# A change to a kernel

A Trainium2 kernel in raw Bass. Each change is traced through the code before it is run; then its result is given, and at the end why.

## The inputs

From the reference program:

~~~python
kernel_name = 'mk_decoder_preln_d1_seqx_r4_7b4e37'
~~~

The reference program's inputs, by name, type and shape:

~~~text
x: float32 [2, 512, 1024]
ctx_4096: float32 [2, 1024, 1024]
L0_attn_Wq: float32 [1024, 4096]
L0_attn_Wk: float32 [1024, 1024]
L0_attn_Wv: float32 [1024, 1024]
L0_attn_Wo: float32 [4096, 1024]
L0_xattn_x1_scale: float32 [1]
L0_xattn_x1_zp: float32 [1]
L0_xattn_x2_scale: float32 [1]
L0_xattn_x2_zp: float32 [1]
L0_ffn_A_w: float32 [512, 1024]
L0_ffn_B_w: float32 [1024, 512]
L0_ffn_Wq_w: float32 [16, 1024]
L0_ffn_keys: float32 [64, 16]
~~~

## The kernel

This version passes the check below. Parts that the changes do not touch are left out, as marked.

~~~python
from contextlib import ExitStack
import numpy as np
import concourse.bass as bass
from concourse import mybir
BACC = {"dynamic_dma_scratch_size": 2048}
P = 128
ALU = mybir.AluOpType
ACT = mybir.ActivationFunctionType
F32 = mybir.dt.float32
F32R = mybir.dt.float32r
BF16 = mybir.dt.bfloat16
HEAD = 128
# ... lines 13 to 32 left out
SUMS = {"S1": 1, "S3": 2, "S2": 3, "S4": 4}
# ... lines 34 to 49 left out
UNITS = 64
HALVES = 16
SEQ = ("P1", "P6", "P2", "P7", "P5", "P4", "P3")
NARROW_HEADS = ([("q", h) for h in range(4, 16, 2)] + [("k", 4)] + [("q", h) for h in range(16, 26, 2)] + [("k", 6)]
                + [("q", h) for h in range(26, 32, 2)])
NARROW = len(NARROW_HEADS)
JOBS = 7 * NARROW
# ... lines 57 to 59 left out
JOB_UNIT = [u for u, p in PLACES[:JOBS]]
LAST_JOB_UNIT = JOB_UNIT[-1]
SHORT = [u for u in range(2, LAST_JOB_UNIT + 1) if (u, 1) not in JOB_AT]
# ... lines 63 to 65 left out
PAIRS = 8
FIRST_STEPS = 2 * PAIRS
STEP_AT = {(u, p): 2 * n + p for n, u in enumerate(range(UNITS + 1 - PAIRS, UNITS + 1)) for p in (0, 1)}
EARLY = 2 * PAIRS + PAIRS // 2
WO_PIECES = [(n, q) for n in (0, 1, 3, 2) for q in range(PAIRS)]
O_STORES = {(0, 0): ("A00", "S2", "S3", "S4"), (1, 0): ("S1",), (0, 1): ("A01",), (1, 1): ("N11",)}
def build(nc, x, ctx_in, Wq, Wk, Wv, Wo, x1s, x1z, x2s, x2z, A_w, B_w, Wr, keys, cos_in, sin_in, out):
# ... lines 73 to 80 left out
    def hold(es, mark=""):
        def sb(name, shape, dt):
            return es.enter_context(nc.sbuf_tensor(name, shape, dt))
        def sem(name):
            return es.enter_context(nc.semaphore(mark + name))
        return sb, sem
    with ExitStack() as whole:
# ... lines 88 to 100 left out
        banks = whole.enter_context(nc.psum_tensor("banks", [P, 8, 512], F32))
        qk_dram = nc.dram_tensor("qk_dram", [GROUPS * (HPG + 1), NB, P, H], F32, kind="Internal").ap()
        v_dram = nc.dram_tensor("v_dram", [NB * S, GROUPS * HEAD], F32, kind="Internal").ap()
        o_dram = {n: nc.dram_tensor(f"o_{n}", [2 * PAIRS, P, H], F32, kind="Internal").ap()
                  for n in ("A00", "A01", "N11", "S1", "S2", "S3", "S4")}
# ... lines 106 to 159 left out
        with ExitStack() as es:
# ... lines 161 to 169 left out
            shared = (resid, ident, identb, stats, moments, rstd, lnw, mean_rstd, scal, calc, scl, one, raw,
                      a_rows, b_rows, q2, ctx_pairs, q1, row_sum, banks, KT, TT, TPB, H)
# ... lines 172 to 190 left out
def quant_constants(nc, scal, calc, D, link):
    S1, Z1, S2, Z2 = (scal[:, n:n + 1] for n in range(4))
    R1, R2, Z1M, Z2M, S12, COL, ROW, BOTH, T0, T1 = (calc[:, n:n + 1] for n in range(10))
    nc.vector.reciprocal(R1, S1)
    nc.vector.reciprocal(R2, S2)
    nc.vector.tensor_scalar(Z1M, Z1, -MIDDLE, None, ALU.add)
    nc.vector.tensor_scalar(Z2M, Z2, -MIDDLE, None, ALU.add)
    link(nc.vector.tensor_tensor(S12, S1, S2, ALU.mult))
# ... lines 199 to 216 left out
def attention(nc, held, es, x_t, Wq, Wk, Wv, Wo, cos_in, sin_in, quant_in, ctx_rows, qk_dram, v_dram, o_dram,
              A_w, B_w, pair_kept, proj, heads, narrow, outp, resid, ident, identb, stats, moments, rstd, lnw, mean_rstd, scal,
              calc, scl, one, raw, a_rows, b_rows, q2, ctx_pairs, q1, row_sum, banks, KT, TT, TPB, H):
# ... lines 220 to 229 left out
    score = banks[:, 0:3, :]
    turned = banks[:, 3:5, :]
    mixed = banks[:, 5, :]
# ... lines 233 to 259 left out
    job_done, job_p1, job_read, turn_made = sem("job_done"), sem("job_p1"), sem("job_read"), sem("turn_made")
    q_kept = [sem(f"q_kept{n}") for n in range(2)]
    s_added = {n: sem(f"added_{n}") for n in ("S1", "S2", "S3", "S4")}
# ... lines 263 to 267 left out
    step_done, out_read, wt_first, wt_sum = sem("step_done"), sem("out_read"), sem("wt_first"), sem("wt_sum")
# ... lines 269 to 271 left out
    def alpha(s, fb):
        return banks[:, (6 if s in (1, 2) else 0) + fb, :]
    def beta(fb):
        return banks[:, 2 + fb, :]
    def gamma(s, fb):
        return banks[:, (6 if s == LASTP else 4) + fb, :]
# ... lines 278 to 305 left out
    def fill_bank(f):
        return banks[:, 6 + f % 2 if f in (4, 5) else 2 + f % 4 if f < 24 else 2 + f % 2, :
# ... lines 308 to 318 left out
        kind, head = NARROW_HEADS[e]
        return (Wk, head, head) if kind == "k" else (Wq, head, GROUPS + head)
    def panel_of(kind, head):
        return NARROW_HEADS.index((kind, head - head % 2))
    def turning_job(u):
        return 7 * panel_of("q", 4 * (u // 8) + u % 4) + 5 + batch_of(u) if u >= 8 else None
    def steps_of(u):
        return [STEP_AT[u, p] for p in (0, 1) if (u, p) in STEP_AT]
    def job_bank(j):
        return banks[:, 6 + j % 2, :]
# ... lines 329 to 356 left out
    def step_bank(m, t):
        return banks[:, 4 * (m % 2) + t, :]
    def step_banks(m, tp):
        return banks[:, 4 * (m % 2) + 2 * tp:4 * (m % 2) + 2 * tp + 2, :]
# ... lines 361 to 369 left out
    def _(sp):
# ... lines 371 to 415 left out
        def keep_turned(j):
# ... lines 417 to 420 left out
            sp.wait_ge(turn_made, 2 * e + b + 1)
            for n, (x, y) in enumerate(((0, 1), (1, 0))):
                rows = slice(64 * n, 64 * n + 64)
                sp.dma_start(qk_dram[head + n, b, 64 * x:64 * x + 64], made_half(b, 0)[rows, :]).then_inc(q_kept[b], 16)
                sp.dma_start(qk_dram[head + n, b, 64 * y:64 * y + 64], made_half(b, 1)[rows, :]).then_inc(q_kept[b], 16)
# ... lines 426 to 448 left out
        def load_first(f):
# ... lines 450 to 452 left out
            if f < 2:
                sp.wait_ge(job_read, 6 * NARROW - 1 + f)
# ... lines 455 to 460 left out
        def load_step(s):
# ... lines 462 to 466 left out
            name = {"P2": "A01", "P3": "S4", "P6": "S2", "P7": "S3", "P5": "S1", "P4": "N11"}[OUT[m]]
            if q == 0 and name[0] == "S":
                sp.wait_ge(s_added[name], 16 * {"S1": 3, "S2": 7, "S3": 4, "S4": 10}[name])
            elif q == PAIRS - 2 and name in ("S1", "S2", "S4"):
                sp.wait_ge(s_added[name], 16 * {"S1": 4, "S2": 8, "S4": 12}[name])
# ... lines 472 to 515 left out
        for u in range(1, UNITS):
# ... lines 517 to 519 left out
            if u == LAST_JOB_UNIT:
                load_first(0)
            if u == LAST_JOB_UNIT + 1:
# ... lines 523 to 527 left out
            if u == LAST_JOB_UNIT + 1:
# ... lines 529 to 531 left out
            for j in jobs_of(u):
                if j % 7 == 6 and j // 7 + 2 < NARROW:
                    load_narrow(j // 7 + 2)
            if u == LAST_JOB_UNIT:
                load_first(1)
            if 2 <= u <= LAST_JOB_UNIT + 1:
# ... lines 538 to 544 left out
            if u > LAST_JOB_UNIT + 1:
# ... lines 546 to 581 left out
    def _(pool):
# ... lines 583 to 589 left out
        def w_low(n):
            s, p = ORDER[n]
            pool.wait_ge(w_hi, n + 1)
            nc.gpsimd.tensor_tensor(wring[:, 1, n % 3, :], factor(s, p), as32(wring[:, 0, n % 3, :]),
                                    ALU.subtract).then_inc(w_lo, 1)
        def weight_sum(s, name):
            use = 16 * (s // 2 + 1)
            if name == "S1":
# ... lines 598 to 600 left out
            elif name == "S3":
                nc.gpsimd.tensor_tensor(quarter(s, "A10"), quarter(s, "A00"), quarter(s, "A10"),
                                        ALU.subtract).then_inc(w_sum, 1)
            elif name == "S2":
                pool.wait_ge(w_sum, 4 * s + SUMS["S3"])
                nc.gpsimd.tensor_tensor(quarter(s, "A00"), ta[:], quarter(s, "A00"), ALU.subtract).then_inc(w_sum, 1)
            else:
                pool.wait_ge(w_sum, 4 * s + SUMS["S2"])
                nc.gpsimd.tensor_tensor(quarter(s, "A01"), quarter(s, "A01"), quarter(s, "A00"),
                                        ALU.subtract).then_inc(w_sum, 1)
        def t1(t):
            pool.wait_ge(t3_sum, TPB)
            nc.gpsimd.tensor_tensor(right(t, 0), right(t, 0), left(t, 0), ALU.subtract).then_inc(t_sum, 1)
        def t4(t):
            pool.wait_ge(t_sum, 2 * TPB)
            pool.wait_ge(fill_turned, TPB + t + 1)
            nc.gpsimd.tensor_tensor(left(t, 1), left(t, 1), left(t, 0), ALU.subtract).then_inc(t_sum, 1)
        def k_low(h):
            pool.wait_ge(kv_hi, 2 * h + 1)
            nc.gpsimd.tensor_tensor(kT[1][:, h % 2, :], kv_raw[:, 0, :], as32(kT[0][:, h % 2, :]),
                                    ALU.subtract).then_inc(kv_lo, 1)
        def v_low(h):
            pool.wait_ge(kv_hi, 2 * h + 2)
            nc.gpsimd.tensor_tensor(vv[1][:, h % 2, :, :], kv_raw[:, 1, :].rearrange("p (j c) -> p j c", c=HEAD),
                                    as32(vv[0][:, h % 2, :, :]), ALU.subtract).then_inc(kv_lo, 1)
        def q_low(u):
            pool.wait_ge(q_hi, u + 1)
            nc.gpsimd.tensor_tensor(qh[1][:, u % 2, :], q_raw[:, u % 2, :], as32(qh[0][:, u % 2, :]),
                                    ALU.subtract).then_inc(q_lo, 1)
        def narrow_low(j):
            pool.wait_ge(n_hi, j + 1)
            nc.gpsimd.tensor_tensor(split(n_ring(1, j)), n_factor(j), split(as32(n_ring(0, j))), ALU.subtract
                                    ).then_inc(n_lo, 1)
            if j % 7 == 0:
                e = j // 7
                pool.wait_ge(n_lo, j + 1)
                pool.wait_ge(n_sum, 4 * e + SUMS["S3"])
                nc.gpsimd.tensor_tensor(n_quarter(e, "A00"), split(n_ta[:]), n_quarter(e, "A00"),
                                        ALU.subtract).then_inc(n_sum, 1)
        def narrow_sums(j):
            e, use = j // 7, 16 * (j // 14 + 1)
            if j % 7 == 0:
                if e:
                    pool.wait_ge(n_lo, 7 * (e - 1) + SEQ.index("P5") + 1)
# ... lines 645 to 647 left out
                nc.gpsimd.tensor_tensor(n_quarter(e, "A10"), n_quarter(e, "A00"), n_quarter(e, "A10"),
                                        ALU.subtract).then_inc(n_sum, 1)
            elif j % 7 == 6:
                pool.wait_ge(n_sum, 4 * e + SUMS["S2"])
                nc.gpsimd.tensor_tensor(n_quarter(e, "A01"), n_quarter(e, "A01"), n_quarter(e, "A00"),
                                        ALU.subtract).then_inc(n_sum, 1)
        def turn_added(j):
# ... lines 655 to 659 left out
            if b:
                nc.gpsimd.tensor_tensor(x, q_made[:, 1, :], x, ALU.subtract)
                nc.gpsimd.tensor_tensor(y, y, q_made[:, 0, :], ALU.add).then_inc(turn_made, 1)
            else:
                nc.gpsimd.tensor_tensor(x, x, q_made[:, 0, :], ALU.subtract)
                nc.gpsimd.tensor_tensor(y, q_made[:, 1, :], y, ALU.add).then_inc(turn_made, 1)
        def accumulate(name, source, g, before):
            k = 4 * (g % 4)
            if before:
                pool.wait_ge(s_added[name], 16 * before)
            nc.gpsimd.dma_start(out=o_dram[name][k:k + 4].rearrange("k p c -> (k p) c"),
                                in_=o_dram[source][k:k + 4].rearrange("k p c -> (k p) c"),
                                accum_op=ALU.add, max_dma_last_dim=8192).then_inc(s_added[name], 16)
        def accumulate_negated(g, n):
            if n == 0:
# ... lines 675 to 681 stand in the diff
            for n in (8 * g + 2, 8 * g + 3):
                pool.wait_ge(o_kept[n % 2], o_count(n))
            accumulate("S4", "A01", g, 4 + 2 * (g - 4))
        def first_low(f):
            pool.wait_ge(fa_hi, f + 1)
            nc.gpsimd.tensor_tensor(oa[1][:, f % 2, :, 0:256], oraw[:, f % 2, :, 0:256],
                                    as32(oa[0][:, f % 2, :, 0:256]), ALU.subtract).then_inc(fa_lo, 1)
        pool.wait_ge(ln_out_v, 3)
        w_low(0)
        w_low(1)
        w_low(2)
        weight_sum(0, "S1")
        w_low(3)
        pool.wait_ge(ln_out_v, 5)
        weight_sum(0, "S3")
# ... lines 697 to 702 left out
        weight_sum(0, "S2")
        for n in range(5, len(ORDER)):
            s, p = ORDER[n]
            if s >= 2 and p == "P2":
                weight_sum(s, "S1")
            if s == 1 and p == "P6":
                weight_sum(s, "S1")
            if s >= 1 and p == "P6":
                weight_sum(s, "S3")
                weight_sum(s, "S2")
            if p == "P3":
                weight_sum(s, "S4")
            w_low(n)
        k_low(0)
        v_low(0)
        q_low(0)
        q_low(1)
        for j in jobs_of(1):
            narrow_sums(j)
# ... lines 722 to 727 stand in the diff
                narrow_low(j)
            for p in (1, 2):
                if (u - 1, p) in JOB_AT:
                    turn_added(JOB_AT[u - 1, p])
            for j in jobs_of(u + 1)[1:]:
                narrow_low(j)
            if u == LAST_JOB_UNIT:
# ... lines 735 to 741 stand in the diff
                    first_low(f)
            if u % 4 == 2:
                if (u, 0) in JOB_AT:
                    turn_added(JOB_AT[u, 0])
                if half_of(u) + 1 < HALVES:
                    k_low(half_of(u) + 1)
# ... lines 748 to 754 stand in the diff
        pool.wait_ge(pair_added, PAIRED // 2)
        nc.gpsimd.tensor_copy(identb, ident[:]).then_inc(ident_made, 1)
        nc.gpsimd.memset(one, 1.0).then_inc(one_made, 1)
        pool.wait_ge(step_done, 2)
        accumulate_plain(GROUPS - 1)
        accumulate_negated(GROUPS - 1, 0)
        pool.wait_ge(step_done, PAIRS + 2)
        accumulate_negated(GROUPS - 2, 1)
        pool.wait_ge(step_done, PAIRS + 5)
        accumulate_negated(GROUPS - 1, 1)
        pool.wait_ge(step_done, 2 * PAIRS + 2)
        accumulate_negated(GROUPS - 2, 2)
        pool.wait_ge(step_done, 3 * PAIRS)
        accumulate_negated(GROUPS - 1, 2)
    @block.scalar
    def _(act):
# ... lines 771 to 792 left out
        def w_high(n):
# ... lines 794 to 798 left out
            else:
                act.wait_ge(w_sum, 4 * s + SUMS[{"P6": "S2", "P7": "S3", "P5": "S1", "P3": "S4"}[p]])
# ... lines 801 to 816 left out
        def narrow_high(j):
# ... lines 818 to 821 left out
                act.wait_ge(p_done, done(LASTP, "P5", 1))
            else:
                act.wait_ge(job_done, j - 3)
            if p in ("P1", "P2", "P4"):
                act.wait_ge(n_in[e % 2][int(FACTOR[p][2])], 16 * (e // 2 + 1))
            else:
                act.wait_ge(n_sum, 4 * e + SUMS[{"P6": "S2", "P7": "S3", "P5": "S1", "P3": "S4"}[p]])
            nc.scalar.copy(split(n_ring(0, j)), n_factor(j)).then_inc(n_hi, 1)
        def keep_job(j):
            if SEQ[j % 7] == "P1":
                act.wait_ge(job_done, j + 1)
                nc.scalar.copy(n_p1[:], job_bank(j)).then_inc(job_p1, 1)
        def first_high(f):
            q = f % PAIRS
            act.wait_ge(o_in[f % 2], 16 * (f // 2 + 1))
# ... lines 837 to 843 stand in the diff
            nc.scalar.copy(oa[0][:, f % 2, :, 0:256], oraw[:, f % 2, :, 0:256]).then_inc(fa_hi, 1)
            act.wait_ge(w00_in[q // 4], 64)
            nc.scalar.copy(ob[0][:, f % 2, :, :], w00[:, 2 * q:2 * q + 2, :]).then_inc(fb_hi, 1)
        def keep_second_pass():
            act.wait_ge(first_done, FIRST_STEPS)
            for n in range(2):
                nc.scalar.copy(p1[:, 2 + n, :], banks[:, 6 + n, :]).then_inc(first_read, 1)
        def step_high(s):
            m, q = s // PAIRS, s % PAIRS
            act.wait_ge(o_in[s % 2], 16 * (FIRST_STEPS // 2 + s // 2 + 1))
            if s < 2:
                act.wait_ge(first_done, FIRST_STEPS - 1 + s)
            else:
                act.wait_ge(step_done, s - 1)
            nc.scalar.copy(oa[0][:, s % 2, :, :], oraw[:, s % 2, :, :]).then_inc(oa_hi, 1)
# ... lines 859 to 940 left out
        for u in range(UNITS):
# ... lines 942 to 948 left out
            if u == LAST_JOB_UNIT + 1:
# ... lines 950 to 962 left out
            if (u + 1, 0) in STEP_AT:
                first_high(STEP_AT[u + 1, 0])
            if (u, 0) in JOB_AT:
                keep_job(JOB_AT[u, 0])
            if (u + 1, 1) in STEP_AT and u > LAST_JOB_UNIT:
                first_high(STEP_AT[u + 1, 1])
# ... lines 969 to 990 left out
    def _(dve):
# ... lines 992 to 1005 left out
        def fill_low(f):
            dve.wait_ge(fill_hi, f + 1)
            nc.vector.tensor_tensor(fill_place(f, 1), fill_bank(f), as32(fill_place(f, 0)),
                                    ALU.subtract).then_inc(fill_lo, 1)
        def t3(t):
            dve.wait_ge(fill_turned, FILLED["P3"] - TPB + t + 1)
            nc.vector.tensor_tensor(right(t, 1), right(t, 1), right(t, 0), ALU.subtract).then_inc(t3_sum, 1)
# ... lines 1013 to 1083 left out
        def read_job(j):
# ... lines 1085 to 1104 left out
            elif p == "P4":
                if e:
                    dve.wait_ge(turn_made, 2 * e)
# ... lines 1108 to 1112 left out
            else:
                dve.wait_ge(job_read, 6 * e + 4)
                dve.wait_ge(turn_made, 2 * e + 1)
# ... lines 1116 to 1125 left out
        def probs_low(u):
            for c in range(3):
                sl = slice(chunk_at(u, c), chunk_at(u, c) + CHUNK_WIDTH[c])
                dve.wait_ge(pT_hi, 3 * u + c + 1)
                nc.vector.tensor_tensor(pT[1][:, sl], turned_chunk(turned, mixed, c), as32(pT[0][:, sl]),
                                        ALU.subtract).then_inc(pT_lo, 1)
# ... lines 1132 to 1149 left out
        def add_pair(u):
# ... lines 1151 to 1154 left out
            nc.vector.tensor_tensor(o_st[0][:, H - P:H], o_st[0][:, H - P:H], turned[:, 1, 0:P],
                                    ALU.subtract if batch_of(u) else ALU.add).then_inc(pair_added, 1)
        def first_weight_low(f):
            q = f % PAIRS
            dve.wait_ge(fb_hi, f + 1)
            nc.vector.tensor_tensor(ob[1][:, f % 2, :, :], w00[:, 2 * q:2 * q + 2, :], as32(ob[0][:, f % 2, :, :]),
                                    ALU.subtract).then_inc(fb_lo, 1)
        def keep_first_pass():
            dve.wait_ge(first_done, PAIRS)
            for n in range(2):
                nc.vector.tensor_copy(p1[:, n, :], banks[:, 6 + n, :]).then_inc(first_read, 1)
        def step_low(s):
            m, q = s // PAIRS, s % PAIRS
            dve.wait_ge(oa_hi, s + 1)
            nc.vector.tensor_tensor(oa[1][:, s % 2, :, :], oraw[:, s % 2, :, :], as32(oa[0][:, s % 2, :, :]),
                                    ALU.subtract).then_inc(oa_lo, 1)
            dve.wait_ge(ob_hi, s + 1)
            nc.vector.tensor_tensor(ob[1][:, s % 2, :, :], out_factor(m, q), as32(ob[0][:, s % 2, :, :]),
                                    ALU.subtract).then_inc(ob_lo, 1)
        def wt(m, q):
            b00, b10, b11, b01 = (w00[:, 2 * q:2 * q + 2, :], w10[:, 2 * q:2 * q + 2, :], w11[:, 2 * q:2 * q + 2, :],
                                  w01_pair(q))
            if m == 0:
                dve.wait_ge(w01_in[q // 4], 64)
                nc.vector.tensor_tensor(b01, b01, b00, ALU.subtract).then_inc(wt_first, 1)
            elif m == 1:
                dve.wait_ge(wt_first, q + 1)
                nc.vector.tensor_tensor(b11, b11, b01, ALU.subtract).then_inc(wt_sum, 1)
            elif m == 2:
                dve.wait_ge(wt_sum, q + 1)
                nc.vector.tensor_tensor(b00, b11, b00, ALU.subtract).then_inc(wt_sum, 1)
            else:
                nc.vector.tensor_tensor(b10, b10, b11, ALU.subtract).then_inc(wt_sum, 1)
        def rows(b, half, tp):
            t = TPB * b + 2 * tp
            return resid[:, t:t + 2, half * 512:half * 512 + 512]
        def p1_pair(tp):
            return p1[:, 2 * tp:2 * tp + 2, :]
        def read_banks(m):
            p = OUT[m]
            dve.wait_ge(step_done, PAIRS * (m + 1))
            for tp in range(2):
                b = step_banks(m, tp)
                if p == "P2":
                    dve.wait_ge(first_read, 4)
                    for t in (2 * tp, 2 * tp + 1):
                        dve.wait_ge(x_in[t], 32)
                    nc.vector.tensor_tensor(rows(0, 0, tp), b, rows(0, 0, tp), ALU.add).then_inc(out_read, 1)
                elif p == "P3":
                    nc.vector.tensor_tensor(rows(0, 1, tp), b, rows(0, 1, tp), ALU.add).then_inc(out_read, 1)
                elif p == "P6":
# ... lines 1206 to 1214 stand in the diff
            for tp in range(2):
                if p == "P2":
                    link(nc.vector.tensor_tensor(rows(0, 0, tp), p1_pair(tp), rows(0, 0, tp), ALU.add))
                elif p == "P6":
                    link(nc.vector.tensor_tensor(rows(0, 1, tp), p1_pair(tp), rows(0, 1, tp), ALU.add))
        def add_copy(tp, half):
            dve.wait_ge(out_read, 2 * OUT.index("P7") + 2)
            for t in (2 * tp, 2 * tp + 1):
                dve.wait_ge(x_in[TPB + t], 32)
            link(nc.vector.tensor_tensor(rows(1, half, tp), p1_pair(tp), rows(1, half, tp), ALU.add))
        def quant_ctx(n):
            dve.wait_ge(c_scaled, n + 1)
            nc.vector.tensor_scalar(raw[:, n % 2, :], raw[:, n % 2, :], 255.0, MAGIC, ALU.min, ALU.add
                                    ).then_inc(c_rounded, 1)
        def pair_ctx(q):
            dve.wait_ge(c_quant, 2 * q + 2)
            nc.vector.tensor_tensor(ctx_pairs[:, q, :], q2[:, 2 * q, :], q2[:, 2 * q + 1, :], ALU.add)
# ... lines 1232 to 1289 left out
                break
            c11(s, 0)
            c11(s, 1)
            if s in TURNED:
                c11_turn(s, 0)
                c11_turn(s, 1)
            c01(s, 0)
            c01(s, 1)
            if s == 1:
                dve.wait_ge(scal_in, 64)
                quant_constants(nc, scal, calc, D, link)
        c11(LASTP, 0)
        dve.wait_ge(mask_made, 1)
        for u in range(UNITS):
            if u > 0:
# ... lines 1305 to 1311 stand in the diff
            if u == 0:
                c11(LASTP, 1)
            if u == 1:
                c01(LASTP, 1)
            if u in SHORT:
                normalise(u)
            if (u - 1, 2) in JOB_AT:
# ... lines 1319 to 1325 stand in the diff
            if 0 < u <= PAIRED and u % 2 == 0:
                add_pair(u - 1)
            if u == 0:
                c01(LASTP, 0)
            if (u, 0) in JOB_AT:
                read_job(JOB_AT[u, 0])
            if (u, 2) in JOB_AT:
                read_job(JOB_AT[u, 1])
            if (u, 1) in STEP_AT and STEP_AT[u, 1] == PAIRS - 1:
                keep_first_pass()
            if (u + 1, 0) in STEP_AT:
                first_weight_low(STEP_AT[u + 1, 0])
        probs_low(UNITS - 1)
        first_weight_low(FIRST_STEPS - 1)
        for s in range(STEPS):
            m, q = s // PAIRS, s % PAIRS
            step_low(s)
            if 4 <= s < 4 + PAIRS:
                wt(0, s - 4)
            if 1 <= m < 4:
# ... lines 1346 to 1362 stand in the diff
        round_rows(nc, raw[:, 0, :], q1[:, 0, :], row_sum[:, 0:1], link)
    @block.tensor
    def _(pe):
        pe.wait_ge(ident_made, 1)
        def fill(f):
            p, t = FILLS[f]
            if p in ("P1", "P2"):
                pe.wait_ge(ln_out_v if SCALED[t][0] == "v" else ln_out_a, SCALED[t][1])
                src = left(t, 0 if p == "P1" else 1)
            elif p == "P3":
                pe.wait_ge(ln_out_v if SCALED[TPB + t][0] == "v" else ln_out_a, SCALED[TPB + t][1])
                src = right(t, 1)
            elif p == "P7":
                pe.wait_ge(t3_sum, t + 1)
# ... lines 1377 to 1505 left out
        def first_step(f):
# ... lines 1507 to 1509 left out
            if f == 0:
                pe.wait_ge(job_read, 6 * NARROW)
            if f == PAIRS:
                pe.wait_ge(first_read, 2)
            for k in range(2):
                for n in range(2):
                    for i, (a, c) in enumerate(PASSES):
                        ins = nc.tensor.matmul(banks[:, 6 + n, :], oa[a][:, f % 2, k, n * P:(n + 1) * P],
# ... lines 1518 to 1520 left out
        def place(u, n):
            if (u, n) in JOB_AT:
                job(JOB_AT[u, n])
            if (u, n) in STEP_AT:
                first_step(STEP_AT[u, n])
        def step(s):
# ... lines 1527 to 1535 left out
            if q == 0 and m >= 2:
                pe.wait_ge(out_read, 2 * (m - 1))
# ... lines 1538 to 1543 left out
            ins.then_inc(step_done, 1)
        for n in range(WARM):
            nc.tensor.transpose(banks[:, 7, 0:P], ident[:], ident[:])
# ... lines 1547 to 1581 left out
        pe.wait_ge(out_read, 10)
# ... lines 1583 to 1588 left out
def mix_and_experts(nc, held, es, out_t, Wr, keys, bT, resid, ident, identb, stats, moments, rstd, lnw, mean_rstd,
                    scal, calc, scl, one, raw, a_rows, b_rows, q2, ctx_pairs, q1, row_sum, banks, KT, TT, TPB, H):
# ... lines 1591 to 1605 left out
    keysT = sb("keysT", [ROUTER, EXPERTS], F32)
    v1 = raw
    q1T = sb("q1T", [P, 2, KT, P], BF16)
    part = sb("part", [P, 2, 512], F32)
    norm = sb("norm", [P, D], F32)
    xe = [sb(f"xe_{n}", [P, KT, P], F32R) for n in ("hi", "lo")]
    zg = sb("zg", [P, N], F32)
    zT = [sb(f"zT_{n}", [P, NT, P], F32R) for n in ("hi", "lo")]
    seen = sb("seen", [P, EXPERTS], F32)
    left = sb("left", [P, 2, EXPERTS], F32)
    weight = sb("weight", [P, 3, EXPERTS], F32)
    top = sb("top", [P, 2, 8], F32)
    peak = sb("peak", [P, 3], F32)
    pb = [banks[:, 0, :], banks[:, 1, :]]
    HALF = (EXPERTS + N) // 2
# ... lines 1621 to 1627 stand in the diff
    dve_link = sem("dve_link_e")
    v_scaled, v_quant, q_turned, q_copied = sem("v_scaled"), sem("v_quant"), sem("q_turned"), sem("q_copied")
    q_moved = sem("q_moved")
    f_turned, f_hi, f_lo = sem("f_turned"), sem("f_hi"), sem("f_lo")
    p_done = sem("p_done")
    sum_done, col_done = sem("sum_done"), sem("col_done")
    last_read = sem("last_read")
    row_done = sem("row_done")
    col_added = sem("col_added")
    var2, root2, scl2 = sem("var2"), sem("root2"), sem("scl2")
    m_read, m_added = sem("m_read"), sem("m_added")
    var3, root3, scale3 = sem("var3"), sem("root3"), sem("scale3")
    n_done = sem("n_done")
    mT_done, mT_hi, mT_lo = sem("mT_done"), sem("mT_hi"), sem("mT_lo")
    s_read = sem("s_read")
    z_done, z_gated = sem("z_done"), sem("z_gated")
    peak_done, exp_done = sem("peak_done"), sem("exp_done_e")
# ... lines 1645 to 1651 stand in the diff
        if i + AHEAD < TT:
            pb_order += [("mul", 2 * (i + AHEAD)), ("mul", 2 * (i + AHEAD) + 1)]
        if i == 0:
            lb_order += [("b", f) for f in range(6)]
        if i >= 1:
            lb_order += [("z", i - 1)]
            pb_order += [("out", 2 * (i - 1)), ("out", 2 * (i - 1) + 1)]
        if i == 1:
            lb_order += [("b", f) for f in range(6, 8)]
        if i + 1 < TT:
            lb_order += [("x", 2 * i + 2), ("x", 2 * i + 3)]
    lb_order += [("z", TT - 1)]
    pb_order += [("out", 2 * TT - 2), ("out", 2 * TT - 1)]
    LB = {f: n for n, f in enumerate(lb_order)}
    in_lb = [f for f in lb_order if f[0] != "z"]
    IN_LB = {f: n for n, f in enumerate(in_lb)}
    PB = {f: n for n, f in enumerate(pb_order)}
    def target(kind, f):
        if kind == "x":
            return [x[:, 4 * (f % 2):4 * (f % 2) + 4, :] for x in xe]
        if kind == "a":
            return [x[:, 4 * (f % 2):4 * (f % 2) + 4, (f // 2) * P:(f // 2 + 1) * P] for x in aT]
        if kind == "b":
# ... lines 1675 to 1681 stand in the diff
        sp.dma_start(kraw[:], keys).then_inc(k_in, 16)
        sp.dma_start(rraw[:], Wr).then_inc(r_in, 16)
        def move_turned(t):
            sp.wait_ge(v_quant, t)
            sp.wait_ge(p_done, PB["mul", 2 * (t - 2) + 1] + 1)
            if t > BY_PE:
                sp.wait_ge(q_moved, 16 * (t - BY_PE))
            sp.dma_start(q1T[:, t % 2, :, :], q1[:, t % 2, :], transpose=True).then_inc(q_moved, 16)
        move_turned(BY_PE)
        for t in range(TT - 1):
            if t + 4 < TT:
                move_turned(t + 4)
            sp.wait_ge(o_added, 2 * t + 2)
            sp.dma_start(out_t[t], resid[:, t, :]).then_inc(stored, 16)
        for half in range(2):
# ... lines 1697 to 1710 left out
    def _(act):
# ... lines 1712 to 1722 left out
        def copy_turned(t):
            act.wait_ge(q_turned, t + 1)
            if t == 2:
                act.wait_ge(p_done, PB["mul", 2 * (t - 2) + 1] + 1)
            nc.scalar.copy(q1T[:, t % 2, :, :], qb).then_inc(q_copied, 1)
        def high(kind, f):
            act.wait_ge(f_turned, LB[kind, f] + 1)
            if kind == "x" and f >= 2:
                act.wait_ge(z_done, f // 2)
            if kind == "z" and f >= 1:
                act.wait_ge(p_done, PB["out", 2 * f - 1] + 1)
            if kind == "k":
                nc.scalar.copy(keysT[:], filled(kind, f)[0:ROUTER, 0, 0:EXPERTS]).then_inc(f_hi, 1)
            else:
                nc.scalar.copy(target(kind, f)[0], filled(kind, f)).then_inc(f_hi, 1)
# ... lines 1738 to 1749 left out
        def normalise(t):
            act.wait_ge(scale3, t + 1)
            if t >= 1:
                act.wait_ge(f_turned, LB["x", 2 * t - 1] + 1)
            nc.scalar.activation(norm[:], resid[:, t, :], ACT.Identity, bias=mean_rstd[:, t:t + 1],
                                 scale=rstd[:, t:t + 1]).then_inc(n_done, 1)
        def column_term(n):
            act.wait_ge(sum_done, n + 1)
            nc.scalar.activation(colterm[:, n // 2, (n % 2) * 512:(n % 2) * 512 + 512], banks[:, n, :],
                                 ACT.Identity, bias=BOTH, scale=COL).then_inc(col_done, 1)
        def exponentials(t):
            act.wait_ge(peak_done, t + 1)
            nc.scalar.activation(weight[:, 0, :], seen[:], ACT.Exp, bias=peak[:, 0:1]).then_inc(exp_done, 1)
        def highs(kind, fills):
            for f in fills:
                high(kind, f)
        column_term(0)
        column_term(1)
        copy_turned(0)
# ... lines 1769 to 1779 stand in the diff
        high("a", 4)
        read_product(1)
        act.wait_ge(mT_done, 1)
        nc.scalar.copy(mT[0], mb.rearrange("p (k e) -> p k e", e=EXPERTS)).then_inc(mT_hi, 1)
        highs("a", range(5, 8))
        copy_turned(2)
        highs("x", range(2))
        highs("b", range(2))
        late_root(0)
        root(1)
        highs("b", range(2, 4))
        read_product(2)
        normalise(1)
        highs("b", range(4, 6))
        exponentials(0)
        highs("x", (2, 3))
        high("z", 0)
        root(2)
        normalise(2)
        highs("b", range(6, 8))
# ... lines 1800 to 1802 left out
        highs("x", (4, 5))
        read_product(4)
        root(3)
        high("z", 1)
        normalise(3)
        scale_tile(5)
        for i in range(2, TT):
# ... lines 1810 to 1815 left out
            if i > 2:
                high("z", i - 1)
# ... lines 1818 to 1822 left out
            if i + 1 < TT:
                highs("x", (2 * i + 2, 2 * i + 3))
            if i + 2 < TT:
                normalise(i + 2)
        high("z", TT - 1)
    @block.vector
    def _(dve):
# ... lines 1830 to 1852 left out
        def low(kind, f):
            dve.wait_ge(f_hi, LB[kind, f] + 1)
            if kind == "k":
                dve.wait_ge(f_lo, LB[kind, f])
                dve.sem_inc(f_lo, 1)
                return
            h, l = target(kind, f)
            nc.vector.tensor_tensor(l, filled(kind, f), h.bitcast(F32), ALU.subtract).then_inc(f_lo, 1)
# ... lines 1861 to 1879 left out
        def gate(t):
# ... lines 1881 to 1893 left out
            if t >= 1:
                dve.wait_ge(f_turned, LB["z", t - 1] + 1)
# ... lines 1896 to 1898 left out
                    zg[:, lo * RANK:hi * RANK].rearrange("p (e r) -> p e r", r=RANK),
                    bank[:, at:at + n * RANK].rearrange("p (e r) -> p e r", r=RANK),
                    weight[:, 2, lo:hi].unsqueeze(2).to_broadcast([P, n, RANK]), ALU.mult)
            ins.then_inc(z_gated, 1)
        def add_out(t, half):
            sl = slice(half * 512, half * 512 + 512)
            n = PB["out", 2 * t + half]
            dve.wait_ge(p_done, n + 1)
            nc.vector.tensor_tensor(resid[:, t, sl], pb[n % 2], resid[:, t, sl], ALU.add).then_inc(o_added, 1)
        def lows(kind, fills):
            for f in fills:
                low(kind, f)
        for n in (1, 0):
            ts = slice(TPB + 2 * n, TPB + 2 * n + 2)
# ... lines 1913 to 1927 stand in the diff
        low("a", 5)
        dve.wait_ge(mT_hi, 1)
        nc.vector.tensor_tensor(mT[1], mb.rearrange("p (k e) -> p k e", e=EXPERTS), mT[0].bitcast(F32),
                                ALU.subtract).then_inc(mT_lo, 1)
        lows("a", range(6, 8))
        lows("x", range(2))
        late_stats(TPB + 1)
        add_product(1)
        product_stats(1)
        row_term(2)
        lows("b", range(2))
        scale_of(1)
        quantise(3)
        lows("b", range(2, 4))
        add_product(2)
        lows("b", range(4, 6))
        gate(0)
        lows("x", (2, 3))
        product_stats(2)
        low("z", 0)
# ... lines 1948 to 1950 left out
        lows("b", range(6, 8))
# ... lines 1952 to 1956 left out
        lows("x", (4, 5))
# ... lines 1958 to 1962 left out
        low("z", 1)
        for i in range(2, TT):
            if 2 < i < TT - AHEAD:
                add_product(i + AHEAD)
            if i > 2:
                low("z", i - 1)
# ... lines 1969 to 1977 left out
            if i + 1 < TT:
                lows("x", (2 * i + 2, 2 * i + 3))
# ... lines 1980 to 1984 left out
        low("z", TT - 1)
        add_out(TT - 1, 0)
        add_out(TT - 1, 1)
    @block.tensor
    def _(pe):
        def pb_free(kind, f):
            n = PB[kind, f] - 2
            if n < 0:
                return
            was = pb_order[n][0]
            pe.wait_ge({"mul": m_read, "out": o_added}[was], sum(x[0] == was for x in pb_order[:n + 1]))
        def turn_fill(kind, f):
            b = filled(kind, f)
            if kind == "a" and f < 2:
                pe.wait_ge(last_read, 2)
# ... lines 2000 to 2007 stand in the diff
                blocks = [(b[:, k, :], norm[:, (4 * (f % 2) + k) * P:(4 * (f % 2) + k + 1) * P]) for k in range(4)]
            elif kind == "a":
                blocks = [(b[:, k, :], a_rows[:, f // 2, (4 * (f % 2) + k) * P:(4 * (f % 2) + k + 1) * P])
                          for k in range(4)]
            elif kind == "b":
                blocks = [(b[:, j, :], b_rows[:, f, j * P:(j + 1) * P]) for j in range(NT)]
            elif kind == "k":
                pe.wait_ge(k_in, 16)
                blocks = [(b[0:ROUTER, 0, 0:EXPERTS], kraw[:])]
            else:
                pe.wait_ge(z_gated, f + 1)
                blocks = [(b[:, j, :], zg[:, j * P:(j + 1) * P]) for j in range(NT)]
            for dst, src in blocks:
                rows = src.shape[0]
                ins = nc.tensor.transpose(dst, src, ident[0:rows, 0:rows])
            ins.then_inc(f_turned, 1)
        def turn_quantised(t):
            if t == 0:
                pe.wait_ge(last_read, 1)
            if t >= 1:
                pe.wait_ge(v_quant, t)
                pe.wait_ge(q_copied, t)
            for k in range(KT):
                ins = nc.tensor.transpose(qb[:, k, :], q1[:, t % 2, k * P:(k + 1) * P], identb[:])
            ins.then_inc(q_turned, 1)
        def multiply(t):
            if t < BY_PE:
                pe.wait_ge(q_copied, t + 1)
            else:
                pe.wait_ge(q_moved, 16 * (t - BY_PE + 1))
            if t == 0:
                pe.wait_ge(col_done, 2)
            for half in range(2):
                pb_free("mul", 2 * t + half)
                for k in range(KT):
                    ins = nc.tensor.matmul(pb[PB["mul", 2 * t + half] % 2], q1T[:, t % 2, k, :],
                                           q2[:, (t // TPB) * KT + k, half * 512:half * 512 + 512],
                                           start=(k == 0), stop=(k == KT - 1))
                ins.then_inc(p_done, 1)
        def router_matrix():
            pe.wait_ge(r_in, 16)
            pe.wait_ge(f_hi, LB["k", 0] + 1)
# ... lines 2050 to 2054 left out
        def hidden(t, ks):
            if ks[0] == 0:
                pe.wait_ge(f_lo, LB["x", 2 * t + 1] + 1)
# ... lines 2058 to 2068 left out
        def expand_last():
            t = TT - 1
            pe.wait_ge(f_hi, LB["z", t] + 1)
            for half in range(2):
# ... lines 2073 to 2078 left out
                if half == 0:
                    pe.wait_ge(f_lo, LB["z", t] + 1)
# ... lines 2081 to 2084 left out
        def expand(t, halves):
# ... lines 2086 to 2088 left out
            pe.wait_ge(f_lo, (LB["z", t] if t else LB["b", KT - 1]) + 1)
# ... lines 2090 to 2094 left out
                                               bT[c][:, j, half * 512:half * 512 + 512],
                                               start=(j == 0 and p == 0), stop=(j == NT - 1 and p == 2))
                ins.then_inc(p_done, 1)
        def turn_fills(kind, fills):
            for f in fills:
                turn_fill(kind, f)
        def column_sum(n):
            for k in range(KT // 2):
                ins = nc.tensor.matmul(banks[:, n, :], one[:],
                                       ctx_pairs[:, (n // 2) * (KT // 2) + k, (n % 2) * 512:(n % 2) * 512 + 512],
                                       start=(k == 0), stop=(k == KT // 2 - 1))
            ins.then_inc(sum_done, 1)
        column_sum(0)
        column_sum(1)
        turn_quantised(0)
# ... lines 2110 to 2119 stand in the diff
        turn_fills("a", range(5, 7))
        turn_quantised(2)
        turn_fill("a", 7)
        turn_fills("x", range(2))
        for i in range(TT):
            if i + AHEAD < TT:
                multiply(i + AHEAD)
            if i == 0:
                turn_fills("b", range(2))
            if i >= 1:
                turn_fill("z", i - 1)
            hidden(i, range(0, KT // 2))
            if i == 0:
                turn_fills("b", range(2, 4))
            if i == 1:
                turn_fills("b", range(6, 8))
            hidden(i, range(KT // 2, KT))
            if i == 0:
                turn_fills("b", range(4, 6))
            if i + 1 < TT:
                turn_fills("x", (2 * i + 2, 2 * i + 3))
# ... lines 2141 to 2144 left out
        turn_fill("z", TT - 1)
# ... lines 2146 to 2169 left out
~~~

## The check

Each version is built for the chip and then run in the instruction-level simulator with its race detector on. The run must end, and the outputs must be finite and agree with the reference within bounds. A version can fail by a data race, a semaphore race, a deadlock, NaN or inf, wrong values, a read of memory that it has not written, or a refusal by the build. The simulator fills memory that was never written with NaN and refuses most reads of bytes that still belong to an earlier tile.

## Change 1, to the kernel above

~~~diff
--- before.py
+++ after.py
@@ -675,7 +675,7 @@
                 for v in (8 * g + 6, 8 * g + 7):
                     pool.wait_ge(o_kept[v % 2], o_count(v))
             if g < 4:
-                accumulate(("S2", "S3", "S4")[n], "S1", g, g)
+                accumulate(("S4", "S2", "S3")[n], "S1", g, g)
             else:
                 accumulate(("S4", "S2", "S1")[n], "N11", g, (4 + 2 * (g - 4) + 1, g, g - 4)[n])
         def accumulate_plain(g):
@@ -722,6 +722,8 @@
         for u in range(UNITS):
             if (u - 1, 0) in JOB_AT and u - 1 < LAST_JOB_UNIT and u % 4 != 3:
                 turn_added(JOB_AT[u - 1, 0])
+            if u == LAST_JOB_UNIT + 1:
+                first_low(1)
             if u >= 1 and u + 1 < UNITS:
                 q_low(u + 1)
             for j in jobs_of(u + 1)[:1]:
@@ -735,7 +737,7 @@
                 first_low(0)
                 turn_added(JOBS - 1)
             elif u == LAST_JOB_UNIT + 1:
-                for f in range(1, 4):
+                for f in range(2, 4):
                     first_low(f)
             else:
                 for f in steps_of(u + 1):
@@ -748,7 +750,9 @@
                     v_low(half_of(u) + 1)
             for j in jobs_of(u + 2):
                 narrow_sums(j)
-            if 2 <= u % 8 <= (4 if u < 56 else 2) and u >= 8:
+            if 8 <= u < 40 and 4 <= u % 8 <= 6:
+                accumulate_negated(u // 8 - 1, u % 8 - 4)
+            if 2 <= u % 8 <= (4 if u < 56 else 2) and u >= 40:
                 accumulate_negated(u // 8 - 1, u % 8 - 2)
             if u % 8 == 6 and 32 <= u < 56:
                 accumulate_plain(u // 8)
@@ -837,7 +841,6 @@
             if f == 0:
                 act.wait_ge(job_done, JOBS)
             if f == 1:
-                act.wait_ge(turn_made, 2 * NARROW)
                 act.wait_ge(q_kept[0], 64 * NARROW)
             if f >= 2:
                 act.wait_ge(first_done, f - 1)
@@ -1206,9 +1209,11 @@
                     nc.vector.tensor_tensor(p1_pair(tp), p1_pair(tp), b, ALU.subtract).then_inc(out_read, 1)
                 elif p == "P7":
                     nc.vector.tensor_tensor(p1_pair(tp), p1_pair(tp), b, ALU.add).then_inc(out_read, 1)
-                else:
-                    nc.vector.tensor_tensor(rows(1, 1, tp), rows(1, 1, tp), b, ALU.subtract)
-                    nc.vector.tensor_tensor(rows(0, 1, tp), rows(0, 1, tp), b, ALU.subtract).then_inc(out_read, 1)
+        def read_banks_twice(m, tp):
+            dve.wait_ge(step_done, PAIRS * (m + 1))
+            b = step_banks(m, tp)
+            nc.vector.tensor_tensor(rows(1, 1, tp), rows(1, 1, tp), b, ALU.subtract)
+            nc.vector.tensor_tensor(rows(0, 1, tp), rows(0, 1, tp), b, ALU.subtract).then_inc(out_read, 1)
         def add_copies(m):
             p = OUT[m]
             dve.wait_ge(out_read, 2 * m + 2)
@@ -1305,7 +1310,7 @@
                 if u == 1:
                     dve.wait_ge(st[0], 16 * (TILES - 8) // 4)
                     dve.wait_ge(st[1], 16 * (TILES - 8) // 4)
-                if (u, 1) in STEP_AT and u > LAST_JOB_UNIT + 1:
+                if u == LAST_JOB_UNIT + 3:
                     first_weight_low(STEP_AT[u, 1])
                 probs_low(u - 1)
             peaks(u)
@@ -1319,7 +1324,7 @@
                 read_job(JOB_AT[u - 1, 2])
             elif (u - 1, 1) in JOB_AT:
                 read_job(JOB_AT[u - 1, 1])
-            if u == LAST_JOB_UNIT + 1:
+            if (u, 1) in STEP_AT and u != LAST_JOB_UNIT + 3:
                 first_weight_low(STEP_AT[u, 1])
             if u not in SHORT:
                 normalise(u)
@@ -1346,17 +1351,21 @@
                 wt(m, q)
             elif m >= 4:
                 quant_ctx(s - 4 * PAIRS)
-            if m == 5 and q < PAIRS - 1:
-                pair_ctx(q)
-            if m >= 1 and q == (6 if m == 1 else 1):
+            if m == 5 and q >= 2:
+                pair_ctx(q - 2)
+            if m == 5 and 1 <= q <= 2:
+                read_banks_twice(4, q - 1)
+            if 1 <= m < 5 and q == (6 if m == 1 else 1):
                 read_banks(m - 1)
-            if m >= 1 and q == (7 if m == 1 else 2):
+            if 1 <= m < 5 and q == (7 if m == 1 else 2):
                 add_copies(m - 1)
             if m == 4 and 3 <= q < 7:
                 add_copy((q - 3) // 2, (q - 3) % 2)
             if m == 5 and 3 <= q < 3 + TPB:
                 row_stats(nc, resid, stats, moments, q - 3, link)
         row_scale_in(nc, moments, lnw, slice(0, TPB), var_ready)
+        pair_ctx(PAIRS - 2)
+        dve.wait_ge(out_read, 10)
         quant_rows(0)
         pair_ctx(PAIRS - 1)
         dve.wait_ge(c_scaled, 2 * KT + 1)
@@ -1621,7 +1630,7 @@
     EXPERTS_A = (HALF - EXPERTS) // RANK
     hb = [banks[:, 2, :], banks[:, 3, :]]
     mb = hb[0]
-    lb = [banks[:, n, :].rearrange("p (k c) -> p k c", c=P) for n in (4, 5)]
+    lb = [banks[:, n, :].rearrange("p (k c) -> p k c", c=P) for n in (4, 5, 7)]
     zb = banks[:, 6, :].rearrange("p (k c) -> p k c", c=P)
     qb = banks[:, 6, :].bitcast(BF16).rearrange("p (k c) -> p k c", c=P)
     r_in, k_in = sem("r_in"), sem("k_in")
@@ -1645,7 +1654,7 @@
     o_added, stored = sem("o_added"), sem("stored")
     Z1, S12 = scal[:, 1:2], calc[:, 4:5]
     COL, ROW, BOTH = (calc[:, n:n + 1] for n in (5, 6, 7))
-    lb_order = [("a", 0), ("a", 1), ("k", 0)] + [("a", f) for f in range(2, 8)]
+    lb_order = [("a", f) for f in range(4)] + [("k", 0)] + [("a", f) for f in range(4, 8)]
     pb_order = [("mul", m) for m in range(2 * AHEAD)]
     lb_order += [("x", 0), ("x", 1)]
     for i in range(TT):
@@ -1675,7 +1684,7 @@
             return [x[:, :, f * P:(f + 1) * P] for x in bT]
         return [x[:] for x in zT]
     def filled(kind, f):
-        return zb if kind == "z" else lb[IN_LB[kind, f] % 2]
+        return zb if kind == "z" else lb[IN_LB[kind, f] % 3]
     block = es.enter_context(nc.Block())
     @block.sync
     def _(sp):
@@ -1769,11 +1778,12 @@
         column_term(2)
         column_term(3)
         highs("a", range(2))
-        high("k", 0)
+        copy_turned(1)
+        high("a", 2)
         scale_tile(2)
         read_product(0)
-        copy_turned(1)
-        highs("a", range(2, 4))
+        high("a", 3)
+        high("k", 0)
         scale_tile(3)
         root(0)
         normalise(0)
@@ -1913,15 +1923,14 @@
             nc.vector.tensor_tensor(resid[:, ts, 0:512], resid[:, ts, 0:512], banks[:, 4 + 2 * n:6 + 2 * n, :],
                                     ALU.subtract).then_inc(last_read, 1)
         quantise(1)
-        lows("a", range(2))
-        low("k", 0)
         row_term(0)
         late_stats(TPB)
+        lows("a", range(3))
         add_product(0)
         product_stats(0)
-        low("a", 2)
+        low("a", 3)
+        low("k", 0)
         scale_of(0)
-        low("a", 3)
         row_term(1)
         quantise(2)
         low("a", 4)
@@ -2000,8 +2009,8 @@
             if kind == "z":
                 if f == 0:
                     pe.wait_ge(q_copied, BY_PE)
-            elif IN_LB[kind, f] >= 2:
-                pe.wait_ge(f_lo, LB[in_lb[IN_LB[kind, f] - 2]] + 1)
+            elif IN_LB[kind, f] >= 3:
+                pe.wait_ge(f_lo, LB[in_lb[IN_LB[kind, f] - 3]] + 1)
             if kind == "x":
                 if f % 2 == 0:
                     pe.wait_ge(n_done, f // 2 + 1)
@@ -2110,10 +2119,11 @@
         column_sum(2)
         column_sum(3)
         turn_fills("a", range(2))
+        turn_quantised(1)
+        turn_fill("a", 2)
+        multiply(0)
+        turn_fill("a", 3)
         turn_fill("k", 0)
-        multiply(0)
-        turn_quantised(1)
-        turn_fills("a", range(2, 4))
         multiply(1)
         turn_fill("a", 4)
         router_matrix()
~~~

### Trace

1. Diff in order.
   - Pool: for g<4 the target order becomes S4, S2, S3, and those calls move from u%8 in 2..4 to 4..6.
   - Pool: `first_low(1)` moves to the top of u=LAST_JOB_UNIT+1.
   - Act: `first_high(1)` loses `act.wait_ge(turn_made, 2 * NARROW)`.
   - DVE: the P5 read splits into `read_banks_twice(4, tp)` at q=1 and q=2. `add_copies(4)` goes, and a wait `out_read` 10 comes after `row_scale_in`.
   - DVE: `first_weight_low` of odd steps moves after `peaks(u)`, except at LAST_JOB_UNIT+3. `pair_ctx` shifts by two steps.
   - Second block: `lb` gets bank 7 as a third slot. The key fill moves after a3. PE, Act and DVE orders change to match.

2. Do the accumulate counts still match? For g=0..3 each of S2, S3, S4 gets one add with `before`=g. The calls are at u=12,13,14, then 20..22, 28..30 and 36..38. At u=38 `accumulate_plain(4)` needs S4 at 16*4. The fourth S4 add is now n=0 at u=36, ahead of it on the Pool queue. At u=42 the N11 add to S4 waits 16*5: four plus plain(4). plain(5) at u=46 waits 6, negated(5) at u=50 waits 7, and the tail plain(7) waits 10 = 4+2+2+2. All are met.

3. Can S1 be overwritten while still a source? S1[0:4] is written by g=4, n=2, at u=44. Its readers were the g=0 adds. S4 g=0..3 are complete by the wait of 5. S2 g=0..3 are complete by `before`=4 at u=43. S3 g=0 is complete by the wait of S3 g=1. For g=7 the S3 g=3 reader is waited for by `load_step` (`s_added` S3, 16*4) on SP, but `step_done` 24 does not show that wait passed. The Pool write waits `step_done` 24; OUT is left out, but neither end of this pair changes its waits. The moved `o_kept` waits ask for v=8g+6 and 8g+7 at u=8g+12, so those stores are further in the past and add no cycle.

4. Does `first_low(1)` block Pool? Steps begin at unit 57: STEP_AT (57,0)=0, (57,1)=1, (58,0)=2. So LAST_JOB_UNIT+1 is 57 by the f=1..3 calls. `first_low(1)` needs `fa_hi` 2, from `first_high(1)`, which needs `o_in[1]` and `q_kept[0]` at 64*16. The latter follows `turn_made` 31, and Pool issued `turn_added(JOBS - 1)` at u=56. Nothing printed makes `first_high(1)` wait for `q_low(58)`. The Act call sits in omitted lines.

5. Does the removed `turn_made` 32 leave an overlap? `q_kept[0]` full shows only `turn_made` 31, since keep_turned for b=0 waits 2*15+0+1=31. The last b=1 add reads `q_made` and its own halves. `oa` or `ob` slot 1 would have to share bytes with those. The placements are left out, so no collision can be read. The kept wait covers the b=0 halves. SP's `load_first(1)` also precedes through `o_in[1]`. This stays a risk without a printed failure.

6. First weight lows. End-of-unit calls give f=0 at u=56, 2 at 57, 4 at 58. Odd ones: u=57 f=1 after peaks, u=58 f=3 after peaks, u=59 f=5 before `probs_low(58)`, u=60 f=7 after peaks, u=63 f=13 after peaks; f=14 at the end of 63, and 15 after the loop. The sequence 0..15 is unbroken. A cycle would need PE to place step (u,1) before the scores that `peaks(u)` awaits. Unit 57 already used this placement, with the same `place` form. `keep_first_pass` at u=60 follows f=7.

7. The split P5 read. `step_bank(4, t)` is banks 0..3, while m=5 uses 4..7, so bank reads do not meet PE. `out_read` reaches 8 from m=0..3, then 9 and 10. PE's m=5 start needs 2*(5-1)=8, and its end wait of 10 is reached. tp=0 updates tiles 0,1 and tp=1 tiles 2,3 of each batch.

8. Same-engine read after write: `row_stats` at q=3 reads resid tile 0, whose columns 512..1023 were written at q=1. The removed `add_copies(4)` held `out_read` 10 between them. The Trainium skill says the Vector drain does not make such a read safe, and names a semaphore or one intervening Vector instruction as removing the staleness. On silicon, many instructions intervene here: the q=2 step lows, `quant_ctx(10)`, the second read, the q=3 lows.
   For an ordering by semaphore: `step_low(43)` waits `oa_hi` 44 and `quant_ctx(11)` waits `c_scaled` 12 from Act. Act consumes `c_rounded` between these. If it passed `c_rounded` 11 first, that is `quant_ctx(10)`, issued after the q=1 write, and the chain closes. Act's order is omitted. Tiles 1..3 follow the linked instructions of the preceding `row_stats`. Only tile 0 rests on Act's order.

9. `pair_ctx(q-2)` for q=2..7 gives pairs 0..5, then 6 and 7 after the loop. Pair 5 waits `c_quant` 12 at q=7, when rounding 15 has been issued. No pair is lost.

10. Bank 7 in the second block. The m=5 results in banks 6,7 are read first (`last_read` 1), and 4,5 second. `turn_fill("a", 0)` waits 2, so a2 in bank 7 follows on the PE queue. Other printed views are banks 0,1 (`pb`), 2,3 (`hb`) and 6 (`zb`, `qb`). None names 7.

11. Fill orders. `lb_order` is a0..a3, k, a4..a7, x0, x1, b0.. and PE issues a0,a1,a2,a3,k,a4,a5,a6,a7. Act highs run in the same order, and DVE lows 0..2, 3, k, 4, 5. Slots: a0→4, a1→5, a2→7, a3→4 after `f_lo` 1, k→5 after 2, a4→7 after 3, a5→4 after 4, a6→5 after 5 (k). The key's `f_lo` increment follows `f_hi` 5 and `f_lo` 4, so the Act read is covered. x2 and later use the entry three back, with LB counting z, so the counts stay right.

12. Cycle check. PE a2 follows `turn_quantised(1)`, needing `v_quant` 1 (DVE `quantise(1)` comes first) and `q_copied` 1. `multiply(0)` needs no low. DVE `lows(range(3))` needs Act a2 after `copy_turned(1)`, both fed. `add_product(0)` follows `read_product(0)`. a3 needs only low a0. k leads to `router_matrix` and mT, as before. No loop appears.

13. The counts, slots and fill orders close. The riskiest new access is the tile 0 read of `row_stats`. Its likely cover is `dve.wait_ge(c_scaled, n + 1)` through Act's earlier wait on DVE rounding, with the dropped `turn_made` wait second. Neither shows a printed failure, so the forecast is a pass, with a data race the main alternative.

Verdict before the run: it passes the check (chance of passing: 64 in 100).

### Result

The version passed the check.

## Why change 1 passed

A near version deadlocked:

~~~text
DeadlockException: Deadlock detected!
simulate(): machine quiescent with 22 timeline(s) still parked — deadlock:
  core 0 I-11671: parked on SemWait { wait: SyncWait { sync_type: semaphore, id: 160, ant_name: Some("q_lo"), wait_mode: sem_ge_imm, wait_value: Some(41), wait_reg: None }, receive_overhead_ns: 12 }
  core 0 I-1656: parked on SemWait { wait: SyncWait { sync_type: semaphore, id: 191, ant_name: Some("added_S4"), wait_mode: sem_ge_imm, wait_value: Some(64), wait_reg: None }, receive_overhead_ns: 8 }
[cut]
~~~

From that version to this one:

~~~diff
--- before.py
+++ after.py
@@ -676,5 +676,5 @@
                     pool.wait_ge(o_kept[v % 2], o_count(v))
             if g < 4:
-                accumulate(("S2", "S3", "S4")[n], "S1", g, g)
+                accumulate(("S4", "S2", "S3")[n], "S1", g, g)
             else:
                 accumulate(("S4", "S2", "S1")[n], "N11", g, (4 + 2 * (g - 4) + 1, g, g - 4)[n])
@@ -751,6 +751,6 @@
             for j in jobs_of(u + 2):
                 narrow_sums(j)
-            if 8 <= u < 40 and u % 8 in (4, 5, 7):
-                accumulate_negated(u // 8 - 1, (4, 5, 7).index(u % 8))
+            if 8 <= u < 40 and 4 <= u % 8 <= 6:
+                accumulate_negated(u // 8 - 1, u % 8 - 4)
             if 2 <= u % 8 <= (4 if u < 56 else 2) and u >= 40:
                 accumulate_negated(u // 8 - 1, u % 8 - 2)
~~~

The change holds at its easiest breaking point, which is Pool's queue order at u=38. There `accumulate_plain(4)` calls `accumulate("S4", "A01", g, 4 + 2 * (g - 4))`, so it waits for `added_S4` at 16*4 = 64. That needs all four S1-into-S4 adds, and those are issued by Pool too.

The near version ran S2, S3, S4 at u%8 = 4, 5, 7. Its fourth S4 add was due at u=39, behind the blocked wait. The message shows exactly this wait, `added_S4` at 64. It also shows a wait for `q_lo` at 41, which is `q_low(40)`, issued by Pool at the top of u=39 and so never reached.

The passing version takes `("S4", "S2", "S3")[n]` at 4, 5, 6. The fourth S4 add is then issued at u=36 with `before` = 3, ahead of the plain add. By the printed order either edit alone would put it ahead, since at u=38 `accumulate_negated` stands before `accumulate_plain` (not run).

The later S4 waits fit: 5 at u=42, 6 at u=46, 7 at u=50, 8 at u=54, 9 at u=58, then 10 and 11 in the tail.

The deciding rule comes from the code and the message: an engine cannot pass a wait whose increment stands later in its own queue.

The trace in hindsight. Step 2 decided it: it put the fourth S4 add at u=36, ahead of the plain add that waits for 64, which is the very order the near run broke. 

Step 13 ranked the tile 0 read of `row_stats` as riskiest; the near run exposed the Pool order instead. The pass settles for the simulator the doubts left open in steps 5 and 8: the dropped `turn_made` wait and the tile 0 read after `add_copies(4)` went. It settles neither for the chip.

Steps that rested on left-out lines include 3 (OUT and the S1 reuse at g=7), 4 (the place of the Act call), 5 (the placement of `oa` and `ob`), 8 (Act's order) and, for other bank users, 10.

To carry over. When accumulating DMAs with count waits are moved on the queue that also issues them, list the adds per target by unit and check that each wait's count is issued ahead of it, above all where two families of adds meet, as at u=38.
